# A change to a kernel

A Trainium2 kernel in raw Bass. Each change is traced through the code before it is run; then its result is given, and at the end why.

## The inputs

From the reference program:

~~~python
kernel_name = 'mk_pixart_seq_d1_seqx_r4_4d4d7d'
~~~

The reference program's inputs, by name, type and shape:

~~~text
x: float32 [4, 1024, 256]
cond_1024: float32 [4, 256]
ctx_768: float32 [4, 77, 192]
L0_xcond_ln1_w: float32 [256]
L0_xcond_ln1_b: float32 [256]
L0_xcond_g1_w: float32 [256, 256]
L0_xcond_g1_b: float32 [256]
L0_xcond_b1_w: float32 [256, 256]
L0_xcond_b1_b: float32 [256]
L0_xcond_ln2_w: float32 [256]
L0_xcond_ln2_b: float32 [256]
L0_xcond_g2_w: float32 [256, 256]
L0_xcond_g2_b: float32 [256]
L0_xcond_b2_w: float32 [256, 256]
L0_xcond_b2_b: float32 [256]
L0_xcond_sa_wq: float32 [256, 1024]
L0_xcond_sa_wkv: float32 [256, 2048]
L0_xcond_sa_wo: float32 [1024, 256]
L0_xcond_sa_bo: float32 [256]
L0_xcond_ca_lnc_w: float32 [192]
L0_xcond_ca_lnc_b: float32 [192]
L0_xcond_ca_wq: float32 [256, 1024]
L0_xcond_ca_wkv: float32 [192, 2048]
L0_xcond_ca_wo: float32 [1024, 256]
L0_xcond_ca_bo: float32 [256]
L0_xcond_ff_w1: float32 [256, 1024]
L0_xcond_ff_b1: float32 [1024]
L0_xcond_ff_w2: float32 [1024, 256]
L0_xcond_ff_b2: float32 [256]
~~~

## The kernel

This version passes the check below. Parts that the changes do not touch are left out, as marked.

~~~python
from contextlib import ExitStack
import numpy as np
import concourse.bass as bass
from concourse import mybir
F32 = mybir.dt.float32
F16 = mybir.dt.float16
ALU = mybir.AluOpType
ACT = mybir.ActivationFunctionType
AX_X = mybir.AxisListType.X
P = 128
B, N, D = 4, 1024, 256
M, DC = 77, 192
H, DH = 16, 64
MID = H * DH
HID = 4 * D
PAIRS = H // 2
TT = N // P
KD = D // P
KM = MID // P
HALF = N // 2
DH2 = 2 * DH
EPS = 1e-5
WS = 64.0
MS = 64.0
def clear_semaphores(nc, sems):
    nc.all_engine_barrier()
    nc.clear_and_free_semaphores(sems)
    nc.all_engine_barrier()
def prepare(nc, tag, consts, x_src, cond, norm, weights, xT_hi, xT_lo, context=None):
    lnw, lnb, gw, gb, bw, bb = norm
    with ExitStack() as ctx:
        def sb(name, shape, dt=F32):
            return ctx.enter_context(nc.sbuf_tensor(f"{tag}_{name}", shape, dt))
        sems = []
        ctx.callback(clear_semaphores, nc, sems)
# ... lines 36 to 72 stand in the diff
        s_wlo = sem("s_wlo")
# ... lines 74 to 84 stand in the diff
            crow = sb("crow", [M, 2, DC])
            s_c = sem("s_c")
            s_cn = sem("s_cn")
# ... lines 88 to 275 stand in the diff
    return (j >> 3) & (B - 1), bass.ds((j & (PAIRS - 1)) * P, P)
def split_product(pe, out, k_tiles, lhs, rhs, lhs_at, rhs_at, start=True, stop=True):
    terms = [(k, a, b) for k in k_tiles for a, b in ((0, 0), (1, 0), (0, 1))]
    for i, (k, a, b) in enumerate(terms):
        ins = pe.matmul(out, lhs[a][lhs_at(k)], rhs[b][rhs_at(k)], start=(start and i == 0),
                        stop=(stop and i == len(terms) - 1))
    return ins
def output_projection(pe, o_hi, o_lo, wo, ps_y, s_y, s_yr, b, s_ot, parts):
    o, last = (o_hi, o_lo), KM - 1
    def product(t, ks, start, stop):
        ts = slice(t * P, (t + 1) * P)
        return split_product(pe, ps_y[t % 4], ks, o, wo, lambda k: (slice(None), k, ts),
                             lambda k: (slice(None), k, slice(None)), start, stop)
    pe.wait_ge(s_ot, 1 + parts * (KM * b + last))
    for t in range(4):
        product(t, range(last), True, False)
    for t in range(4):
        if t == 0:
            pe.wait_ge(s_ot, 1 + parts * (KM * b + last) + 1)
        product(t, (last,), False, True).then_inc(s_y, 1)
# ... lines 296 to 299 left out
def self_attention(nc, consts, x_src, x_dst, bo, xT, wq, wk, wv, wo):
# ... lines 301 to 305 left out
    with ExitStack() as ctx:
        def sb(name, shape, dt=F32):
            return ctx.enter_context(nc.sbuf_tensor(f"sa_{name}", shape, dt))
        def ps(name, shape):
            return ctx.enter_context(nc.psum_tensor(f"sa_{name}", shape, F32))
        def sem(name):
            return ctx.enter_context(nc.semaphore(f"sa_{name}"))
# ... lines 313 to 327 left out
        xr = sb("xr", [P, TT, D])
        bo_row = sb("bo_row", [P, 1, D])
# ... lines 330 to 334 left out
        ps_turn = [ps(f"ps_turn{i}", [P, HALF]) for i in range(2)]
        ps_y = [ps_s[i // 2][:, i % 2 * HALF:i % 2 * HALF + D] for i in range(4)]
        s_init = sem("s_init")
        s_bo = sem("s_bo")
        s_x = sem("s_x")
        s_xb = sem("s_xb")
# ... lines 341 to 345 left out
        s_hi = sem("s_hi")
        s_lo = sem("s_lo")
# ... lines 348 to 372 left out
        block = ctx.enter_context(nc.Block())
        x_v = x_src.rearrange("b (t p) d -> b p t d", p=P)
        y_v = x_dst.rearrange("b (t p) d -> b p t d", p=P)
        @block.sync
        def _(sp):
# ... lines 378 to 382 left out
            def stack(j, par):
                for i in range(2):
                    sp.wait_ge(s_hi, 2 * j + i + 1)
# ... lines 386 to 390 left out
                    sp.wait_ge(s_lo, 2 * j + i + 1)
                    for x in range(2):
                        dst = (k_hl[DH:P], q_lm[0:DH])[i]
                        sp.dma_start(dst[:, par, x, :], lo[DH * x:DH * x + DH, i, :]).then_inc(s_stack[i], 16)
            sp.dma_start(bo_row[:, 0, :], bo.partition_broadcast(P)).then_inc(s_bo, 16)
# ... lines 396 to 399 left out
            for b in range(B):
                if b >= 1:
                    sp.wait_ge(s_out, 16 * b)
                sp.dma_start(xr[:], x_v[b]).then_inc(s_x, 16)
# ... lines 404 to 415 left out
        @block.gpsimd
        def _(pool):
            def rotate(j, i, table):
                pool.wait_ge(s_swap[i], 32 * j + 32)
                if table == 0:
                    pool.tensor_tensor(raw[:, i, :], raw[:, i, :], ropeC[:, :], ALU.mult).then_inc(s_cos, 1)
                else:
                    pool.tensor_tensor(swp[:, i, :], swp[:, i, :], ropeS[:, :], ALU.mult).then_inc(s_sin, 1)
            def low(j, i):
                pool.wait_ge(s_hi, 2 * j + i + 1)
                pool.wait_ge(s_stack[i], 96 * j)
                pool.tensor_tensor(lo[:, i, :], raw[:, i, :], hi[:, i, :], ALU.subtract).then_inc(s_lo, 1)
            def add_probs(g, kt):
# ... lines 429 to 434 left out
                pool.tensor_tensor(acc[:, 0, :], before, probs[:, kt % 2, 0, :], ALU.add).then_inc(s_acc0, 1)
# ... lines 436 to 448 left out
        def _(pe):
            def project(j, first):
                b, cols = pair_at(j)
# ... lines 452 to 461 left out
            def project_v(j):
                b, cols = pair_at(j)
# ... lines 464 to 487 left out
            def scores(par, x, kt, c):
                cs, ks = slice(c * HALF, (c + 1) * HALF), slice(kt * P, (kt + 1) * P)
                pe.matmul(ps_s[x][:, cs], k_hl[:, par, x, ks], q_hh[:, par, x, cs], start=True, stop=False)
                return pe.matmul(ps_s[x][:, cs], k_h1[:, par, x, ks], q_lm[:, par, x, cs], start=False, stop=True)
            def values(par, kt, c):
                cs = slice(c * HALF, (c + 1) * HALF)
# ... lines 494 to 565 left out
        def _(act):
# ... lines 567 to 713 left out
def project_context(nc, consts, cT, wk, wv, k_hh, k_lo, v_all):
    ropeC, ropeS = consts["ropeC"], consts["ropeS"]
    PH = PAIRS // 2
    with ExitStack() as ctx:
        def sb(name, shape, dt=F32):
            return ctx.enter_context(nc.sbuf_tensor(f"cv_{name}", shape, dt))
        sems = []
        ctx.callback(clear_semaphores, nc, sems)
        def sem(name):
            sems.append(nc.alloc_semaphore(f"cv_{name}"))
            return sems[-1]
# ... lines 725 to 738 left out
        s_hi = sem("s_hi")
        s_lo = sem("s_lo")
        s_stack = sem("s_stack")
        block = ctx.enter_context(nc.Block())
# ... lines 743 to 745 left out
        def _(sp):
            for n in range(2):
                sp.wait_ge(s_k_r, PH * (n + 1))
                sp.dma_start(swp[0:P:2, half(n)], raw[1:P:2, half(n)]).then_inc(s_swap[n], 16)
                sp.dma_start(swp[1:P:2, half(n)], raw[0:P:2, half(n)]).then_inc(s_swap[n], 16)
            for n in range(2):
                sp.wait_ge(s_hi, n + 1)
                for x in range(2):
                    for dst in (k_hh[0:DH], k_hh[DH:P]):
                        sp.dma_start(dst[:, half(n), x], hi[DH * x:DH * x + DH, half(n)]).then_inc(s_stack, 16)
                sp.wait_ge(s_lo, n + 1)
                for x in range(2):
                    sp.dma_start(k_lo[:, half(n), x], lo[DH * x:DH * x + DH, half(n)]).then_inc(s_stack, 16)
            sp.wait_ge(s_stack, 16 * 12)
        @block.tensor
        def _(pe):
            for pair in range(PAIRS):
                split_product(pe, banks[pair][:, 0:B * M].rearrange("p (b m) -> p b m", m=M), range(KD), wk, cT,
                              lambda k: (slice(None), k, slice(pair * P, (pair + 1) * P)),
                              lambda k: (slice(None), slice(None), k, slice(0, M))).then_inc(s_k_w, 1)
            for n in range(2 * B):
                b, cs = n // 2, slice(n % 2 * HALF, (n % 2 + 1) * HALF)
                pe.wait_ge(s_k_r, n + 1)
                split_product(pe, banks[n][0:M, :], range(KD), cT, wv, lambda k: (slice(None), b, k, slice(0, M)),
                              lambda k: (slice(None), k, cs)).then_inc(s_v_w, 1)
        @block.scalar
        def _(act):
            for pair in range(PAIRS):
                act.wait_ge(s_k_w, pair + 1)
                act.activation(raw[:, pair], banks[pair][:, 0:B * M].rearrange("p (b m) -> p b m", m=M), ACT.Copy,
                               scale=1.0 / WS).then_inc(s_k_r, 1)
            for n in range(2 * B):
                act.wait_ge(s_v_w, n + 1)
                act.activation(v_all[:, n // 2, n % 2 * HALF:(n % 2 + 1) * HALF], banks[n][0:M, :], ACT.Copy,
                               scale=1.0 / WS).then_inc(s_v_r, 1)
                if n in (1, 5):
                    i = n // 4
                    act.wait_ge(s_rot, i + 1)
                    act.activation(hi[:, half(i)], rot[:, half(i)], ACT.Copy).then_inc(s_hi, 1)
        @block.vector
        def _(dve):
            def rows(buffer, n):
                return buffer[:, half(n)].rearrange("p a b m -> p (a b) m")
            def table(rope):
                return rope[:, 0:M].rearrange("p (a m) -> p a m", a=1).broadcast_to([P, PH * B, M])
            for n in range(2):
                dve.wait_ge(s_k_r, PH * (n + 1))
                dve.tensor_tensor(rows(rot, n), rows(raw, n), table(ropeC), ALU.mult).then_inc(s_cos, 1)
            for n in range(2):
                dve.wait_ge(s_swap[n], 32)
                dve.tensor_tensor(rows(swp, n), rows(swp, n), table(ropeS), ALU.mult).then_inc(s_sin, 1)
                dve.wait_ge(s_cos, n + 1)
                dve.wait_ge(s_sin, n + 1)
                dve.tensor_tensor(rows(rot, n), rows(rot, n), rows(swp, n), ALU.add).then_inc(s_rot, 1)
            for n in range(2):
                dve.wait_ge(s_hi, n + 1)
                dve.tensor_tensor(rows(lo, n), rows(rot, n), rows(hi, n), ALU.subtract).then_inc(s_lo, 1)
def cross_attention(nc, consts, x_src, x_dst, bo, xT, k_hh, k_lo, v_all, wq, wo):
    ropeC, ropeS = consts["ropeC"], consts["ropeS"]
    with ExitStack() as ctx:
        def sb(name, shape, dt=F32):
            return ctx.enter_context(nc.sbuf_tensor(f"ca_{name}", shape, dt))
        def ps(name, shape):
            return ctx.enter_context(nc.psum_tensor(f"ca_{name}", shape, F32))
        def sem(name):
            return ctx.enter_context(nc.semaphore(f"ca_{name}"))
# ... lines 812 to 818 left out
        ident = sb("ident", [P, P])
# ... lines 820 to 835 left out
        s_x = sem("s_x")
        s_xb = sem("s_xb")
# ... lines 838 to 842 left out
        s_hi = sem("s_hi")
        s_lo = sem("s_lo")
# ... lines 845 to 863 left out
        block = ctx.enter_context(nc.Block())
        x_v = x_src.rearrange("b (t p) d -> b p t d", p=P)
        y_v = x_dst.rearrange("b (t p) d -> b p t d", p=P)
        @block.sync
        def _(sp):
# ... lines 869 to 902 left out
        def _(pool):
            def rotate(j, par, used=None):
                if used is not None:
                    pool.wait_ge(s_lo, used)
                pool.wait_ge(s_q_r, 2 * j + 2)
                pool.tensor_tensor(rot[:, par, :], raw[:, par, :], ropeC[:, :], ALU.mult).then_inc(s_cos, 1)
                pool.wait_ge(s_swap[par], 32 * (j >> 1) + 32)
                pool.tensor_tensor(swp[:, par, :], swp[:, par, :], ropeS[:, :], ALU.mult).then_inc(s_sin, 1)
            def normalise(j, par):
                pool.wait_ge(s_inv, 2 * j + 2)
                pool.tensor_tensor(e[:, par, 1], e[:, par, 1],
                                   inv[:, par, 1, :].rearrange("p (t a) -> p t a", a=1).broadcast_to([P, TT, M]),
                                   ALU.mult).then_inc(s_prob1, 1)
            def pick_values(j, par):
                b, cols = pair_at(j)
                pool.tensor_copy(v_pair[:, par, :], v_all[:, b, cols]).then_inc(s_v, 1)
            rotate(0, 0)
            rotate(1, 1)
            rotate(2, 0, 1)
            pick_values(0, 0)
            with pool.Fori(0, B * PAIRS // 2) as gg:
                for par in range(2):
                    g = gg * 2 + par
                    normalise(g, par)
                    pool.wait_ge(s_pv, 1 + g)
                    pick_values(g + 1, 1 - par)
                    rotate(g + 3, 1 - par, g + 2)
        @block.tensor
        def _(pe):
            def project(j, c):
                b, cols = pair_at(j)
                split_product(pe, ps_turn[c][:, :], range(KD), wq, xT, lambda k: (slice(None), k, cols),
                              lambda k: (slice(None), b, k, slice(c * HALF, (c + 1) * HALF))).then_inc(s_q_w, 1)
# ... lines 936 to 943 left out
            def transposes(par, x):
                for t in range(TT):
                    ins = pe.transpose(ps_pt[0:M, t * P:(t + 1) * P], e[:, par, x, t, :], ident[:, :])
# ... lines 947 to 958 left out
            def values(g, par):
# ... lines 960 to 962 left out
                for c in range(2):
                    for x in range(2):
                        cs = slice(c * HALF, (c + 1) * HALF)
                        ins = pe.matmul(ps_o[DH * x:DH * x + DH, cs], v_pair[:, par, DH * x:DH * x + DH],
                                        pT[:, x, cs], start=True, stop=True)
# ... lines 968 to 996 left out
        @block.scalar
        def _(act):
            def evacuate(j, par, c):
                act.wait_ge(s_q_w, 2 * j + c + 1)
                act.activation(raw[:, par, c * HALF:(c + 1) * HALF], ps_turn[c][:, :], ACT.Copy,
                               scale=1.0 / WS).then_inc(s_q_r, 1)
            def high(j, par):
                act.wait_ge(s_rot, j + 1)
                act.activation(hi[:], rot[:, par, :], ACT.Copy).then_inc(s_hi, 1)
            def exponentials(j, par, x):
                act.wait_ge(s_sc_r, 2 * j + x + 1)
                act.activation(e[:, par, x], e[:, par, x], ACT.Exp, scale=float(DH) ** -0.5).then_inc(s_e, 1)
            def untranspose(g, x):
                act.wait_ge(s_pt_w, 2 * g + x + 1)
                act.activation(pT[:, x, :], ps_pt[0:M, :], ACT.Copy).then_inc(s_pt_r, 1)
# ... lines 1012 to 1016 left out
            act.wait_ge(s_lo, 1)
# ... lines 1018 to 1023 left out
            def split_output(g, p):
                act.wait_ge(s_pv, 1 + g + 1)
                act.activation(o_hi[:, p, :], ps_o[:], ACT.Copy).then_inc(s_ohi, 1)
            def iteration(g, p, par, first=False):
# ... lines 1028 to 1033 left out
                act.wait_ge(s_lo, g + 2)
# ... lines 1035 to 1046 left out
        @block.vector
        def _(dve):
            def rotated(j, par):
                dve.wait_ge(s_sin, j + 1)
                dve.wait_ge(s_cos, j + 1)
                dve.tensor_tensor(rot[:, par, :], rot[:, par, :], swp[:, par, :], ALU.add).then_inc(s_rot, 1)
            def low(j, par):
                dve.wait_ge(s_hi, j + 1)
                dve.tensor_tensor(lo[:], rot[:, par, :], hi[:], ALU.subtract).then_inc(s_lo, 1)
            def shift(j, par, x):
                dve.wait_ge(s_sc_w, 2 * j + x + 1)
                dve.reduce_max(mx[:, x, :], ps_sc[:, :, 0:M], AX_X).then_inc(s_mx, 1)
                dve.wait_ge(s_mx, 2 * j + x + 1)
                dve.tensor_tensor(e[:, par, x], ps_sc[:, :, 0:M],
                                  mx[:, x, :].rearrange("p (t a) -> p t a", a=1).broadcast_to([P, TT, M]),
                                  ALU.subtract).then_inc(s_sc_r, 1)
            def totals(j, par, x):
# ... lines 1064 to 1066 left out
                dve.reciprocal(inv[:, par, x, :], total[:, x, :]).then_inc(s_inv, 1)
                if x == 0:
                    dve.wait_ge(s_inv, 2 * j + 1)
                    dve.tensor_tensor(e[:, par, 0], e[:, par, 0],
                                      inv[:, par, 0, :].rearrange("p (t a) -> p t a", a=1).broadcast_to([P, TT, M]),
                                      ALU.mult).then_inc(s_prob0, 1)
            dve.sem_inc(s_ot, 1)
            dve.sem_inc(s_yr, 1)
            for j in range(2):
                rotated(j, j)
                if j == 1:
                    dve.wait_ge(s_stack[0], 64)
                low(j, j)
            shift(0, 0, 0)
            shift(0, 0, 1)
            totals(0, 0, 0)
            dve.wait_ge(s_bo, 16)
            def split_output(g, p):
                dve.wait_ge(s_ohi, g + 1)
                dve.tensor_tensor(o_lo[:, p, :], ps_o[:], o_hi[:, p, :], ALU.subtract).then_inc(s_ot, 1)
            def iteration(g, p, par, first=False):
                shift(g + 1, 1 - par, 0)
                rotated(g + 2, par)
                totals(g, par, 1)
                if not first:
# ... lines 1092 to 1099 stand in the diff
                iteration(b * PAIRS, 0, 0, first=True)
                with dve.Fori(0, PAIRS // 2 - 1) as pp:
                    iteration(b * PAIRS + pp * 2 + 1, pp * 2 + 1, 1)
                    iteration(b * PAIRS + pp * 2 + 2, pp * 2 + 2, 0)
                iteration(b * PAIRS + PAIRS - 1, PAIRS - 1, 1)
                split_output(b * PAIRS + PAIRS - 1, PAIRS - 1)
                dve.wait_ge(s_xb, b + 1)
                for t in range(TT):
                    dve.wait_ge(s_y, TT * b + t + 1)
                    dve.scalar_tensor_tensor(out=xr[:, t, :], in0=ps_y[t % 4], scalar=1.0 / WS, in1=xr[:, t, :],
                                             op0=ALU.mult, op1=ALU.add).then_inc(s_yr, 1)
def feed_forward(nc, tag, x_src, x_dst, b1, b2, xT, w1, w2):
    with ExitStack() as ctx:
        def sb(name, shape, dt=F32):
            return ctx.enter_context(nc.sbuf_tensor(f"{tag}_{name}", shape, dt))
        def sem(name):
            return ctx.enter_context(nc.semaphore(f"{tag}_{name}"))
        hid = sb("hid", [P, 2, N])
        h_hi = sb("h_hi", [P, KM, N], F16)
        h_lo = sb("h_lo", [P, KM, N], F16)
        xr = sb("xr", [P, 2, TT, D])
        b1_col = sb("b1_col", [P, KM])
        b2_row = sb("b2_row", [P, 1, D])
        ps_h = [ctx.enter_context(nc.psum_tensor(f"{tag}_ps_h{i}", [P, N], F32)) for i in range(2)]
        ps_y = [ctx.enter_context(nc.psum_tensor(f"{tag}_ps_y{i}", [P, HALF], F32)) for i in range(4)]
        s_b = sem("s_b")
        s_x = [sem("s_x0"), sem("s_x1")]
        s_xb = sem("s_xb")
        s_h = sem("s_h")
        s_g = sem("s_g")
        s_hi = sem("s_hi")
        s_lo = sem("s_lo")
# ... lines 1132 to 1134 left out
        block = ctx.enter_context(nc.Block())
        x_v = x_src.rearrange("b (t p) d -> b p t d", p=P)
        y_v = x_dst.rearrange("b (t p) d -> b p t d", p=P)
        @block.sync
        def _(sp):
            sp.dma_start(b1_col[:], b1.rearrange("(k p) -> p k", p=P),
                         allow_slow_non_contiguous=True).then_inc(s_b, 16)
            sp.dma_start(b2_row[:, 0, :], b2.partition_broadcast(P)).then_inc(s_b, 16)
            sp.dma_start(xr[:, 0], x_v[0]).then_inc(s_x[0], 16)
            for b in range(B):
                if b + 1 < B:
                    if b >= 1:
                        sp.wait_ge(s_out, 16 * b)
                    sp.dma_start(xr[:, 1 - b % 2], x_v[b + 1]).then_inc(s_x[1 - b % 2], 16)
                sp.wait_ge(s_yr, 1 + TT * b + TT)
                sp.dma_start(y_v[b], xr[:, b % 2]).then_inc(s_out, 16)
            sp.wait_ge(s_out, 16 * B)
        @block.tensor
        def _(pe):
            with pe.Fori(0, B) as b:
                for m in range(KM):
                    n = KM * b + m
                    if m >= 2:
                        pe.wait_ge(s_g, 1 + n - 1)
                    else:
                        pe.wait_ge(s_g, 1 + KM * b)
                    for c in range(2):
                        cs, ms = slice(c * HALF, (c + 1) * HALF), slice(m * P, (m + 1) * P)
                        ins = split_product(pe, ps_h[m % 2][:, cs], range(KD), w1, xT, lambda k, ms=ms: (slice(None), k, ms),
                                            lambda k, cs=cs: (slice(None), b, k, cs))
                    ins.then_inc(s_h, 1)
                pe.wait_ge(s_yr, 1 + TT * b)
                output_projection(pe, h_hi, h_lo, w2, [t[:, 0:D] for t in ps_y], s_y, s_yr, b, s_lo, 1)
        @block.scalar
        def _(act):
            act.sem_inc(s_g, 1)
            act.wait_ge(s_b, 32)
            with act.Fori(0, B) as b:
                for m in range(KM):
                    act.wait_ge(s_h, KM * b + m + 1)
                    if m >= 2:
                        act.wait_ge(s_lo, 1 + KM * b + m - 1)
                    act.activation(hid[:, m % 2, :], ps_h[m % 2][:, :], ACT.Gelu, bias=b1_col[:, m:m + 1],
                                   scale=1.0 / WS).then_inc(s_g, 1)
        @block.vector
        def _(dve):
            dve.sem_inc(s_yr, 1)
            dve.sem_inc(s_lo, 1)
            dve.wait_ge(s_b, 32)
            with dve.Fori(0, B // 2) as bb:
                for par in range(2):
                    b = bb * 2 + par
                    dve.wait_ge(s_x[par], 16 * bb + 16)
                    dve.tensor_tensor(xr[:, par], xr[:, par], b2_row[:].broadcast_to([P, TT, D]),
                                      ALU.add).then_inc(s_xb, 1)
                    for m in range(KM):
                        n = KM * b + m + 1
                        dve.wait_ge(s_g, 1 + n)
                        dve.tensor_copy(h_hi[:, m, :], hid[:, m % 2, :]).then_inc(s_hi, 1)
                        dve.wait_ge(s_hi, n)
                        dve.tensor_tensor(h_lo[:, m, :], hid[:, m % 2, :], h_hi[:, m, :],
                                          ALU.subtract).then_inc(s_lo, 1)
                    dve.wait_ge(s_xb, b + 1)
                    for t in range(TT):
                        dve.wait_ge(s_y, TT * b + t + 1)
                        dve.scalar_tensor_tensor(out=xr[:, par, t, :], in0=ps_y[t % 4][:, 0:D], scalar=1.0 / WS,
                                                 in1=xr[:, par, t, :], op0=ALU.mult, op1=ALU.add).then_inc(s_yr, 1)
def load_constants(nc, consts, cosines, sines):
    with ExitStack() as ctx:
        ident = ctx.enter_context(nc.sbuf_tensor("const_ident", [P, P], F32))
        s_load = ctx.enter_context(nc.semaphore("const_load"))
        s_made = ctx.enter_context(nc.semaphore("const_made"))
        block = ctx.enter_context(nc.Block())
        @block.sync
        def _(sp):
            sp.dma_start(ident[:], consts["identity"]).then_inc(s_load, 16)
            sp.dma_start(consts["ropeC"][:], cosines).then_inc(s_load, 16)
            sp.dma_start(consts["ropeS"][:], sines).then_inc(s_load, 16)
            sp.wait_ge(s_load, 48)
        @block.vector
        def _(dve):
            dve.memset(consts["ones32"][:], 1.0).then_inc(s_made, 1)
            dve.wait_ge(s_load, 48)
            dve.tensor_copy(consts["ident16"][:], ident[:]).then_inc(s_made, 1)
def program(nc, a, identity, cosines, sines, out):
    with ExitStack() as top:
        def keep(name, shape, dt=F32):
            return top.enter_context(nc.sbuf_tensor(name, shape, dt))
        consts = {"identity": identity, "ident16": keep("ident16", [P, P], F16),
                  "ropeC": keep("ropeC", [P, N]), "ropeS": keep("ropeS", [P, N]), "ones32": keep("ones32", [P, DH])}
        x1 = nc.dram_tensor("x_after_self", (B, N, D), F32, kind="Internal").ap()
        x2 = nc.dram_tensor("x_after_cross", (B, N, D), F32, kind="Internal").ap()
        xT = (keep("xT_hi", [P, B, KD, N], F16), keep("xT_lo", [P, B, KD, N], F16))
        load_constants(nc, consts, cosines, sines)
        def units(src, pair, width):
            hi, lo = pair
            rows = src.shape[0]
            if width == N:
                return [(src[k * P:min(rows, (k + 1) * P), :], hi[:, k, :], lo[:, k, :]) for k in range(-(-rows // P))]
            n = N // width
            return [(src[k * P:(k + n) * P, :].rearrange("(k p) n -> p k n", p=P),
                     hi[:, k:k + n, :].rearrange("p k n -> p (k n)"), lo[:, k:k + n, :].rearrange("p k n -> p (k n)"))
                    for k in range(0, rows // P, n)]
        def split_pair(ctx, name, k, width):
            return tuple(ctx.enter_context(nc.sbuf_tensor(f"{name}_{part}", [P, k, width], F16)) for part in ("hi", "lo"))
        norm1 = [a[n] for n in ("ln1_w", "ln1_b", "g1_w", "g1_b", "b1_w", "b1_b")]
        norm2 = [a[n] for n in ("ln2_w", "ln2_b", "g2_w", "g2_b", "b2_w", "b2_b")]
        for tag, src in (("sa", a["x"]), ("ca", x1)):
            with ExitStack() as ctx:
                wq, wo = split_pair(ctx, f"{tag}_wq", KD, MID), split_pair(ctx, f"{tag}_wo", KM, D)
# ... lines 1245 to 1251 left out
                else:
                    cT = tuple(ctx.enter_context(nc.sbuf_tensor(f"cT_{part}", [P, B, KD, M], F16))
                               for part in ("hi", "lo"))
                    prepare(nc, "cap", consts, src, a["cond_1024"], norm1, pieces, *xT,
                            context=(a["ctx_768"], a["ca_lnc_w"], a["ca_lnc_b"], *cT))
# ... lines 1257 to 1267 left out
def rope_tables():
    inv = (np.float32(1.0) / np.float32(10000.0) ** (np.arange(0, DH, 2, dtype=np.float32) / np.float32(DH)))
    ang = inv.astype(np.float32)[:, None] * np.arange(N, dtype=np.float32)[None, :]
    rows = np.arange(P) % DH // 2
# ... lines 1272 to 1287 left out
~~~

## The check

Each version is built for the chip and then run in the instruction-level simulator with its race detector on. The run must end, and the outputs must be finite and agree with the reference within bounds. A version can fail by a data race, a semaphore race, a deadlock, NaN or inf, wrong values, a read of memory that it has not written, or a refusal by the build. The simulator fills memory that was never written with NaN and refuses most reads of bytes that still belong to an earlier tile. The race detector takes semaphore waits and drains, with what follows from them, as order. Queue order serves between TensorE's matmuls and transposes, except in the row-tile case below; on another engine it does not order a compute instruction's write after an earlier compute instruction's read, whatever the distance. It also counts as data races, when nothing orders them, two engines on one PSUM bank and 32-partition quadrant, reads included; two matmuls from different row tiles of one tiling mode into one bank and quadrant; and two Pool instructions in which different Q7 cores both read or both write the same 16 partitions, the cores being counted from each operand's start partition. A wait on an engine's compute instruction covers its earlier compute instructions. Most reads of SBUF or PSUM bytes last written under another tensor's name are refused, padding included.

## Change 1, to the kernel above

~~~diff
--- before.py
+++ after.py
@@ -36,37 +36,30 @@
         def sem(name):
             sems.append(nc.alloc_semaphore(f"{tag}_{name}"))
             return sems[-1]
-        short = [n for n, w in enumerate(weights) if w[0].shape[0] < P]
-        units = weights
-        staged = sb("staged", [P, len(units), N])
+        staged = sb("staged", [P, len(weights), N])
         xs = sb("xs", [P, B, TT, D])
-        xh = sb("xh", [P, 2, TT, D])
-        rows = sb("rows", [P, 4, D])
+        xn = sb("xn", [P, 4, HALF])
+        cols = sb("cols", [P, 4, KD])
         condT = sb("condT", [P, KD, B])
-        cond_wide = sb("cond_wide", [P, KD, B, P])
         gates = sb("gates", [P, 2, KD, D])
-        ones = sb("ones", [P, P])
         ident = sb("ident", [P, P])
-        gam = sb("gam", [P, B, D])
-        bet = sb("bet", [P, B, D])
-        tmp = sb("tmp", [P, B, 2, D])
-        tiles = B * TT
-        cols = tiles + (B if context is not None else 0)
-        stats = sb("stats", [P, cols, 6])
-        mv = sb("mv", [P, cols, 2])
-        var = sb("var", [P, cols])
-        root = sb("root", [P, cols])
-        rstd = sb("rstd", [P, cols])
-        newton = sb("newton", [P, cols])
-        ps_gate = [ctx.enter_context(nc.psum_tensor(f"{tag}_gate{i}", [P, 2, D], F32)) for i in range(4)]
+        tmp = sb("tmp", [P, 2, KD, B])
+        gam = sb("gam", [P, KD, B])
+        bet = sb("bet", [P, KD, B])
+        groups = B + (context is not None)
+        stats = sb("stats", [P, groups, TT, 6])
+        mv = sb("mv", [P, groups, TT, 2])
+        var = sb("var", [P, groups, TT])
+        root = sb("root", [P, groups, TT])
+        rstd = sb("rstd", [P, groups, TT])
+        newton = sb("newton", [P, groups, TT])
+        shift = sb("shift", [P, B, TT])
+        ps_gate = ctx.enter_context(nc.psum_tensor(f"{tag}_gate", [P, 2, KD, B], F32))
         ps_t = [ctx.enter_context(nc.psum_tensor(f"{tag}_t{i}", [P, HALF], F32)) for i in range(4)]
         s_ident = sem("s_ident")
         s_par = sem("s_par")
         s_w = sem("s_w")
         s_x = [sem(f"s_x{b}") for b in range(B)]
-        s_ones = sem("s_ones")
-        s_zero = sem("s_zero")
-        s_wide = sem("s_wide")
         s_gate = sem("s_gate")
         s_tab = sem("s_tab")
         s_whi = sem("s_whi")
@@ -74,11 +67,13 @@
         s_stat = sem("s_stat")
         s_root = sem("s_root")
         s_xc = sem("s_xc")
+        s_tr = sem("s_tr")
         s_xn = sem("s_xn")
-        s_xb = sem("s_xb")
-        s_tr = sem("s_tr")
         s_hi = sem("s_hi")
         s_lo = sem("s_lo")
+        VARIANCE, STEPS = 3, 8
+        order = [0, 1, 2, B, 3] if context is not None else [0, 1, 2, 3]
+        first_w = [0, 0] + [len(weights) * n // (B - 1) for n in range(1, B)]
         if context is not None:
             c_src, c_w, c_b, cT_hi, cT_lo = context
             cs = sb("cs", [M, B, DC])
@@ -88,188 +83,197 @@
             s_ct = sem("s_ct")
             s_chi = sem("s_chi")
             s_clo = sem("s_clo")
-            c_parts = [(k, (P, DC - P)[k], ps_gate[k].rearrange("p a d -> p (a d)")[0:(P, DC - P)[k], 0:B * M])
-                       for k in range(2)]
+            ps_c = [ctx.enter_context(nc.psum_tensor(f"{tag}_c{k}", [P, HALF], F32)) for k in range(2)]
+            c_parts = [(k, rows, ps_c[k][0:rows, 0:B * M]) for k, rows in enumerate((P, DC - P))]
         block = ctx.enter_context(nc.Block())
         @block.sync
         def _(sp):
             x_v = x_src.rearrange("b (t p) d -> b p t d", p=P)
+            sp.dma_start(xs[:, 0], x_v[0]).then_inc(s_x[0], 16)
             sp.dma_start(ident[:], consts["identity"]).then_inc(s_ident, 16)
-            sp.dma_start(xs[:, 0], x_v[0]).then_inc(s_x[0], 16)
             for k in range(KD):
                 sp.dma_start(condT[:, k, :], cond[:, k * P:(k + 1) * P].rearrange("b p -> p b"),
                              allow_slow_non_contiguous=True).then_inc(s_par, 16)
             for i, w in enumerate((gw, bw)):
                 sp.dma_start(gates[:, i], w.rearrange("(k p) n -> p k n", p=P)).then_inc(s_par, 16)
             for i, v in enumerate((lnw, lnb, gb, bb)):
-                sp.dma_start(rows[:, i, :], v.partition_broadcast(P)).then_inc(s_par, 16)
+                sp.dma_start(cols[:, i, :], v.rearrange("(k p) -> p k", p=P),
+                             allow_slow_non_contiguous=True).then_inc(s_par, 16)
             for b in range(1, B):
                 sp.dma_start(xs[:, b], x_v[b]).then_inc(s_x[b], 16)
             if context is not None:
                 sp.dma_start(cs[:], c_src.rearrange("b m d -> m b d")).then_inc(s_c, 16)
                 sp.dma_start(crow[:, 0, :], c_w.partition_broadcast(M)).then_inc(s_c, 16)
                 sp.dma_start(crow[:, 1, :], c_b.partition_broadcast(M)).then_inc(s_c, 16)
-            if short:
-                sp.wait_ge(s_zero, 1)
-            for n, (src, _, _) in enumerate(units):
+            for n, (src, _, _) in enumerate(weights):
                 dst = staged[0:src.shape[0], n, :]
                 if len(src.shape) == 3:
                     dst = dst.rearrange("p (a b) -> p a b", b=src.shape[2])
                 sp.dma_start(dst, src).then_inc(s_w, 16)
         @block.gpsimd
         def _(pool):
-            if context is not None:
-                pool.memset(mv[:, tiles:cols, :], 1.0)
-            pool.memset(ones[:], 1.0).then_inc(s_ones, 1)
-            for n in short:
-                ins = pool.memset(staged[:, n, :], 0.0)
-            if short:
-                ins.then_inc(s_zero, 1)
-            pool.wait_ge(s_tab, 5 * B)
-            for b in range(B):
-                pool.wait_ge(s_xn, b + 1)
-                pool.tensor_tensor(xh[:, b % 2], xh[:, b % 2], bet[:, b:b + 1, :].broadcast_to([P, TT, D]),
-                                   ALU.add).then_inc(s_xb, 1)
-        @block.scalar
-        def _(act):
-            act.wait_ge(s_stat, 3)
-            act.activation(root[:], var[:], ACT.Sqrt).then_inc(s_root, 1)
-            act.wait_ge(s_w, 16 * len(units))
-            for n in range(len(units)):
-                if context is not None and n == len(units) // 2:
-                    for k, rows_k, src in c_parts:
-                        act.wait_ge(s_ct, k + 1)
-                        act.activation(cT_hi[0:rows_k, :, k, :], src.rearrange("p (b m) -> p b m", m=M),
-                                       ACT.Copy).then_inc(s_chi, 1)
-                act.activation(units[n][1], staged[:, n, :], ACT.Copy, scale=WS).then_inc(s_whi, 1)
             for b in range(B):
                 for n in range(4):
                     k, h = n // 2, n % 2
-                    act.wait_ge(s_tr, 4 * b + n + 1)
-                    act.activation(xT_hi[:, b, k, h * HALF:(h + 1) * HALF], ps_t[n][:, :],
-                                   ACT.Copy).then_inc(s_hi, 1)
+                    pool.wait_ge(s_hi, 4 * b + n + 1)
+                    pool.tensor_tensor(xT_lo[:, b, k, h * HALF:(h + 1) * HALF], xn[:, n, :],
+                                       xT_hi[:, b, k, h * HALF:(h + 1) * HALF], ALU.subtract).then_inc(s_lo, 1)
+        @block.scalar
+        def _(act):
+            def deviations(i):
+                group, rows = order[i], M if order[i] == B else P
+                act.wait_ge(s_stat, STEPS * i + VARIANCE)
+                act.activation(root[0:rows, group, :], var[0:rows, group, :], ACT.Sqrt).then_inc(s_root, 1)
+            def normalise(b):
+                act.wait_ge(s_stat, STEPS * (order.index(b) + 1))
+                for t in range(TT):
+                    ins = act.activation(xs[:, b, t, :], xs[:, b, t, :], ACT.Identity, bias=shift[:, b, t:t + 1],
+                                         scale=rstd[:, b, t:t + 1])
+                ins.then_inc(s_xc, 1)
+            deviations(0)
+            normalise(0)
+            for b in range(B):
+                if b + 1 < B:
+                    deviations(order.index(b + 1))
+                    normalise(b + 1)
+                if context is not None and b == 1:
+                    deviations(order.index(B))
+                if context is not None and b == 2:
+                    for k, rows, src in c_parts:
+                        act.wait_ge(s_ct, k + 1)
+                        act.activation(cT_hi[0:rows, :, k, :], src.rearrange("p (b m) -> p b m", m=M),
+                                       ACT.Copy).then_inc(s_chi, 1)
+                for n in range(4):
+                    k, h = n // 2, n % 2
+                    act.wait_ge(s_xn, 4 * b + n + 1)
+                    act.activation(xT_hi[:, b, k, h * HALF:(h + 1) * HALF], xn[:, n, :], ACT.Copy).then_inc(s_hi, 1)
+                if b == 1:
+                    act.wait_ge(s_w, 16 * len(weights))
+                for src, w_hi, _, n in ((*w, n) for n, w in enumerate(weights) if first_w[b] <= n < first_w[b + 1]):
+                    rows = min(P, src.shape[0])
+                    act.activation(w_hi[0:rows], staged[0:rows, n, :], ACT.Copy, scale=WS).then_inc(s_whi, 1)
         @block.tensor
         def _(pe):
+            pe.wait_ge(s_par, 16 * 8)
+            for i in range(2):
+                for m in range(KD):
+                    for k in range(KD):
+                        ins = pe.matmul(ps_gate[:, i, m, :], gates[:, i, k, m * P:(m + 1) * P], condT[:, k, :],
+                                        start=(k == 0), stop=(k == KD - 1))
+            ins.then_inc(s_gate, 1)
             pe.wait_ge(s_ident, 16)
-            if context is not None:
-                pe.wait_ge(s_cn, 3)
-                for k, rows_k, dst in c_parts:
-                    for b in range(B):
-                        ins = pe.transpose(dst[:, b * M:(b + 1) * M], cs[:, b, k * P:k * P + rows_k], ident[0:M, 0:M])
-                    ins.then_inc(s_ct, 1)
-                pe.wait_ge(s_clo, 2)
-            pe.wait_ge(s_par, 16 * 8)
-            pe.wait_ge(s_wide, 1)
             for b in range(B):
-                for i in range(2):
-                    for k in range(KD):
-                        ins = pe.matmul(ps_gate[b][:, i, :], cond_wide[:, k, b, :], gates[:, i, k, :],
-                                        start=(k == 0), stop=(k == KD - 1))
-                ins.then_inc(s_gate, 1)
-            for b in range(B):
-                pe.wait_ge(s_xb, b + 1)
+                pe.wait_ge(s_xc, b + 1)
                 for n in range(4):
                     k, h = n // 2, n % 2
                     if b >= 1:
-                        pe.wait_ge(s_lo, 4 * (b - 1) + n + 1)
+                        pe.wait_ge(s_xn, 4 * (b - 1) + n + 1)
                     for q in range(4):
-                        ins = pe.transpose(ps_t[n][:, q * P:(q + 1) * P], xh[:, b % 2, 4 * h + q, k * P:(k + 1) * P],
+                        ins = pe.transpose(ps_t[n][:, q * P:(q + 1) * P], xs[:, b, 4 * h + q, k * P:(k + 1) * P],
                                            ident[:, :])
                     ins.then_inc(s_tr, 1)
+                if context is not None and b == 2:
+                    pe.wait_ge(s_cn, 3)
+                    for k, rows, dst in c_parts:
+                        for c in range(B):
+                            ins = pe.transpose(dst[:, c * M:(c + 1) * M], cs[:, c, k * P:k * P + rows], ident[0:M, 0:M])
+                        ins.then_inc(s_ct, 1)
         @block.vector
         def _(dve):
+            def variances(i, source, tiles, rows):
+                group = order[i]
+                for t in range(tiles):
+                    ins = dve.bn_stats(stats[0:rows, group, t, :], source[:, group % B, t, :] if group < B
+                                       else source[:, t, :])
+                ins.then_inc(s_stat, 1)
+                dve.wait_ge(s_stat, STEPS * i + 1)
+                for t in range(tiles):
+                    ins = dve.bn_aggr(mv[0:rows, group, t, :], stats[0:rows, group, t, :])
+                ins.then_inc(s_stat, 1)
+                dve.wait_ge(s_stat, STEPS * i + 2)
+                dve.tensor_scalar(var[0:rows, group, 0:tiles], mv[0:rows, group, 0:tiles, 1], EPS, None,
+                                  ALU.add).then_inc(s_stat, 1)
+            def reciprocals(i, tiles, rows):
+                group = order[i]
+                at = (slice(0, rows), group, slice(0, tiles))
+                dve.wait_ge(s_root, i + 1)
+                dve.reciprocal(rstd[at], root[at]).then_inc(s_stat, 1)
+                dve.wait_ge(s_stat, STEPS * i + 4)
+                dve.tensor_tensor(newton[at], rstd[at], rstd[at], ALU.mult).then_inc(s_stat, 1)
+                dve.wait_ge(s_stat, STEPS * i + 5)
+                dve.scalar_tensor_tensor(out=newton[at], in0=newton[at], scalar=-0.5, in1=var[at], op0=ALU.mult,
+                                         op1=ALU.mult).then_inc(s_stat, 1)
+                dve.wait_ge(s_stat, STEPS * i + 6)
+                ins = dve.scalar_tensor_tensor(out=rstd[at], in0=newton[at], scalar=1.5, in1=rstd[at], op0=ALU.add,
+                                               op1=ALU.mult)
+                if group == B:
+                    ins.then_inc(s_stat, 2)
+                    return
+                ins.then_inc(s_stat, 1)
+                dve.wait_ge(s_stat, STEPS * i + 7)
+                dve.scalar_tensor_tensor(out=shift[:, group, :], in0=mv[:, group, :, 0], scalar=-1.0, in1=rstd[at],
+                                         op0=ALU.mult, op1=ALU.mult).then_inc(s_stat, 1)
+            def tables():
+                def wide(i, n):
+                    return cols[:, i:i + n, :].rearrange("p i (k a) -> p (i k) a", a=1).broadcast_to([P, n * KD, B])
+                dve.wait_ge(s_gate, 1)
+                dve.tensor_tensor(tmp.rearrange("p i k b -> p (i k) b"), ps_gate.rearrange("p i k b -> p (i k) b"),
+                                  wide(2, 2), ALU.add).then_inc(s_tab, 1)
+                dve.wait_ge(s_tab, 1)
+                for i, dst in enumerate((gam, bet)):
+                    dve.scalar_tensor_tensor(out=dst[:], in0=tmp[:, 0], scalar=1.0, in1=wide(i, 1), op0=ALU.add,
+                                             op1=ALU.mult).then_inc(s_tab, 1)
+                dve.wait_ge(s_tab, 3)
+                dve.tensor_tensor(bet[:], bet[:], tmp[:, 1], ALU.add).then_inc(s_tab, 1)
+                dve.wait_ge(s_tab, 4)
+            def context_norm():
+                dve.wait_ge(s_c, 48)
+                variances(order.index(B), cs, B, M)
+                reciprocals(order.index(B), B, M)
+                dve.wait_ge(s_stat, STEPS * (order.index(B) + 1))
+                for b in range(B):
+                    ins = dve.tensor_scalar(cs[:, b, :], cs[:, b, :], mv[0:M, B, b, 0:1], rstd[0:M, B, b:b + 1],
+                                            ALU.subtract, ALU.mult)
+                ins.then_inc(s_cn, 1)
+                for i, op in enumerate((ALU.mult, ALU.add)):
+                    dve.wait_ge(s_cn, i + 1)
+                    dve.tensor_tensor(cs[:], cs[:], crow[:, i:i + 1, :].broadcast_to([M, B, DC]), op).then_inc(s_cn, 1)
             if context is not None:
                 dve.memset(cT_hi[DC - P:P, :, 1, :], 0.0)
                 dve.memset(cT_lo[DC - P:P, :, 1, :], 0.0)
-            dve.wait_ge(s_par, 16 * 8)
-            dve.wait_ge(s_ones, 1)
-            for k in range(KD):
-                for b in range(B):
-                    ins = dve.tensor_scalar(cond_wide[:, k, b, :], ones[:, :], condT[:, k, b:b + 1], None, ALU.mult)
-            ins.then_inc(s_wide, 1)
+            for n, (src, w_hi, w_lo) in enumerate(weights):
+                if src.shape[0] < P:
+                    dve.memset(w_hi[src.shape[0]:P], 0.0)
+                    dve.memset(w_lo[src.shape[0]:P], 0.0)
+            dve.wait_ge(s_x[0], 16)
+            variances(0, xs, TT, P)
+            reciprocals(0, TT, P)
             for b in range(B):
-                dve.wait_ge(s_x[b], 16)
-                for t in range(TT):
-                    ins = dve.bn_stats(stats[:, b * TT + t, :], xs[:, b, t, :])
-            if context is not None:
-                dve.wait_ge(s_c, 48)
-                for b in range(B):
-                    ins = dve.bn_stats(stats[0:M, tiles + b, :], cs[:, b, :])
-            ins.then_inc(s_stat, 1)
-            dve.wait_ge(s_stat, 1)
-            for n in range(cols):
-                rows_n = P if n < tiles else M
-                ins = dve.bn_aggr(mv[0:rows_n, n, :], stats[0:rows_n, n, :])
-            ins.then_inc(s_stat, 1)
-            dve.wait_ge(s_stat, 2)
-            dve.tensor_scalar(var[:], mv[:, :, 1], EPS, None, ALU.add).then_inc(s_stat, 1)
-            dve.wait_ge(s_root, 1)
-            dve.reciprocal(rstd[:], root[:]).then_inc(s_stat, 1)
-            dve.wait_ge(s_stat, 4)
-            dve.tensor_tensor(newton[:], rstd[:], rstd[:], ALU.mult).then_inc(s_stat, 1)
-            dve.wait_ge(s_stat, 5)
-            dve.scalar_tensor_tensor(out=newton[:], in0=newton[:], scalar=-0.5, in1=var[:], op0=ALU.mult,
-                                     op1=ALU.mult).then_inc(s_stat, 1)
-            dve.wait_ge(s_stat, 6)
-            dve.scalar_tensor_tensor(out=rstd[:], in0=newton[:], scalar=1.5, in1=rstd[:], op0=ALU.add,
-                                     op1=ALU.mult).then_inc(s_stat, 1)
-            dve.wait_ge(s_stat, 7)
-            if context is not None:
-                for b in range(B):
-                    n = tiles + b
-                    ins = dve.tensor_scalar(cs[:, b, :], cs[:, b, :], mv[0:M, n, 0:1], rstd[0:M, n:n + 1],
-                                            ALU.subtract, ALU.mult)
-                ins.then_inc(s_cn, 1)
-                dve.wait_ge(s_cn, 1)
-                dve.tensor_tensor(cs[:], cs[:], crow[:, 0:1, :].broadcast_to([M, B, DC]), ALU.mult).then_inc(s_cn, 1)
-                dve.wait_ge(s_cn, 2)
-                dve.tensor_tensor(cs[:], cs[:], crow[:, 1:2, :].broadcast_to([M, B, DC]), ALU.add).then_inc(s_cn, 1)
-            def tokens(b):
-                if b >= 2:
-                    dve.wait_ge(s_tr, 4 * (b - 1))
-                for t in range(TT):
-                    n = b * TT + t
-                    ins = dve.tensor_scalar(xh[:, b % 2, t, :], xs[:, b, t, :], mv[:, n, 0:1], rstd[:, n:n + 1],
-                                            ALU.subtract, ALU.mult)
-                ins.then_inc(s_xc, 1)
-                dve.wait_ge(s_xc, b + 1)
+                if b + 1 < B:
+                    dve.wait_ge(s_x[b + 1], 16)
+                    variances(order.index(b + 1), xs, TT, P)
+                    reciprocals(order.index(b + 1), TT, P)
                 if b == 0:
-                    dve.wait_ge(s_tab, 5 * B)
-                dve.tensor_tensor(xh[:, b % 2], xh[:, b % 2], gam[:, b:b + 1, :].broadcast_to([P, TT, D]),
-                                  ALU.mult).then_inc(s_xn, 1)
-            def tokens_lo(b):
+                    tables()
+                if context is not None and b == 1:
+                    context_norm()
                 for n in range(4):
-                    k, h = n // 2, n % 2
-                    dve.wait_ge(s_hi, 4 * b + n + 1)
-                    dve.tensor_tensor(xT_lo[:, b, k, h * HALF:(h + 1) * HALF], ps_t[n][:, :],
-                                      xT_hi[:, b, k, h * HALF:(h + 1) * HALF], ALU.subtract).then_inc(s_lo, 1)
-            if context is not None:
-                for k, rows_k, src in c_parts:
-                    dve.wait_ge(s_chi, k + 1)
-                    dve.tensor_tensor(cT_lo[0:rows_k, :, k, :], src.rearrange("p (b m) -> p b m", m=M),
-                                      cT_hi[0:rows_k, :, k, :], ALU.subtract).then_inc(s_clo, 1)
-            for b in range(B):
-                dve.wait_ge(s_gate, b + 1)
-                for i in range(2):
-                    dve.tensor_tensor(tmp[:, b, i, :], ps_gate[b][:, i, :], rows[:, 2 + i, :], ALU.add).then_inc(s_tab, 1)
-            for b in range(B):
-                dve.wait_ge(s_tab, 2 * b + 2)
-                for i, dst in enumerate((gam, bet)):
-                    dve.scalar_tensor_tensor(out=dst[:, b, :], in0=tmp[:, b, 0, :], scalar=1.0, in1=rows[:, i, :],
-                                             op0=ALU.add, op1=ALU.mult).then_inc(s_tab, 1)
-            for b in range(B):
-                dve.wait_ge(s_tab, 2 * B + 2 * b + 2)
-                dve.tensor_tensor(bet[:, b, :], bet[:, b, :], tmp[:, b, 1, :], ALU.add).then_inc(s_tab, 1)
-            for b in range(B):
-                tokens(b)
-                for n in range(b * len(units) // B, (b + 1) * len(units) // B):
+                    dve.wait_ge(s_tr, 4 * b + n + 1)
+                    if b >= 1:
+                        dve.wait_ge(s_lo, 4 * (b - 1) + n + 1)
+                    dve.tensor_scalar(xn[:, n, :], ps_t[n][:, :], gam[:, n // 2, b:b + 1], bet[:, n // 2, b:b + 1],
+                                      ALU.mult, ALU.add).then_inc(s_xn, 1)
+                if context is not None and b == 2:
+                    for k, rows, src in c_parts:
+                        dve.wait_ge(s_chi, k + 1)
+                        dve.tensor_tensor(cT_lo[0:rows, :, k, :], src.rearrange("p (b m) -> p b m", m=M),
+                                          cT_hi[0:rows, :, k, :], ALU.subtract).then_inc(s_clo, 1)
+                for n in range(first_w[b], first_w[b + 1]):
+                    src, w_hi, w_lo = weights[n]
+                    rows = min(P, src.shape[0])
                     dve.wait_ge(s_whi, n + 1)
-                    _, w_hi, w_lo = units[n]
-                    dve.scalar_tensor_tensor(out=w_lo, in0=staged[:, n, :], scalar=WS, in1=w_hi, op0=ALU.mult,
-                                             op1=ALU.subtract).then_inc(s_wlo, 1)
-                if b >= 1:
-                    tokens_lo(b - 1)
-            tokens_lo(B - 1)
+                    dve.scalar_tensor_tensor(out=w_lo[0:rows], in0=staged[0:rows, n, :], scalar=WS,
+                                             in1=w_hi[0:rows], op0=ALU.mult, op1=ALU.subtract).then_inc(s_wlo, 1)
 def pair_at(j):
     if isinstance(j, int):
         return j // PAIRS % B, bass.ds(j % PAIRS * P, P)
@@ -1092,8 +1096,8 @@
                     split_output(g - 1, p - 1)
                 dve.wait_ge(s_stack[1 - par], 64 * (((g + 1) >> 1) + 1))
                 low(g + 2, par)
+                shift(g + 1, 1 - par, 1)
                 totals(g + 1, 1 - par, 0)
-                shift(g + 1, 1 - par, 1)
             with dve.Fori(0, B) as b:
                 dve.wait_ge(s_x, 16 * b + 16)
                 dve.tensor_tensor(xr[:], xr[:], bo_row[:].broadcast_to([P, TT, D]), ALU.add).then_inc(s_xb, 1)
~~~

### Trace

1. The hunks, in order.
- Setup: drops `units`, `xh`, `rows`, `cond_wide`, `ones`, `s_ones`, `s_zero`, `s_wide` and `s_xb`. Adds `xn`, `cols`, `shift` and a single `ps_gate` [P,2,KD,B]. `stats`, `mv`, `var`, `root`, `rstd` and `newton` become [P, groups, TT(,·)].
- Constants: `VARIANCE, STEPS = 3, 8`, plus `order` and `first_w`. The context gets its own `ps_c` tensors.
- Sync: the x load comes first, and the parameter vectors go to `cols`.
- Pool: only computes `xT_lo`. The memsets of `mv`, `ones` and `staged` are gone.
- Scalar: per-group Sqrt, in-place normalisation of `xs`, `cT_hi`, `xT_hi`, `w_hi`.
- Tensor: gate matmuls, transposes of `xs`, then context transposes.
- Vector: per-group statistics, tables, context norm, `xn`, `cT_lo`, `w_lo`.
- Cross attention: `shift(g+1,1-par,1)` moves before `totals(g+1,1-par,0)`.

2. Parameter counts. Two condT loads, two gate loads and four cols loads make 8 × 16 = 128, equal to `pe.wait_ge(s_par, 16 * 8)`. Vector reads `cols` in `tables()` after `s_gate` 1, which the PE raises after that wait. This closes.

3. Gate algebra. Lhs `gates[:, i, k, m*P:(m+1)*P]` with rhs condT [P,B] gives [P,B] for output feature m. All four (i,m) groups share one bank, but each closes before the next starts, so a later `first_mm` clears only the bits of finished sums. `gam` is (1+t0)·lnw, and `bet` is (1+t0)·lnb+t1 after `s_tab` 3. Reads of `gam` and `bet` come after `s_tab` 4. The values are right.

4. PSUM size. Gate, 4 `ps_t` and 2 `ps_c` make 7 banks if each takes one, out of 8. `ps_gate` is only 64 bytes per partition. Whether the builder rounds it up to a bank is not printed, so no finding rests on it.

5. Does `s_stat` count correctly? Variances add 3. Reciprocals add 4th, 5th, 6th, 7th and the shift 8th, so 8 per ordinary group. The context group adds three, then three, then `ins.then_inc(s_stat, 2)`: also 8. For order [0,1,2,4,3] the thresholds of group 3 are 35 and 40, which agree.

6. Deadlock among Scalar, Vector and PE? First trip: Vector does group 0 to 3, Scalar's `deviations(0)` raises root 1, Vector reaches 8, and `normalise(0)` raises `s_xc` 1. At b=1 Scalar runs `deviations` of index 2, `normalise(2)` at 24, then index 3 at 27. Vector issues index 2 and then `context_norm`, which waits `s_root` 4 after producing 27. It proceeds. At b=2 Scalar waits 35, then 40, then `s_ct`. The PE needs `s_cn` 3, raised at Vector's b=1. At b=3 nothing new is needed. `first_w` is [0,0,L/3,2L/3,L] (floored), and Scalar and Vector use the same ranges. No cycle.

7. `xn` reuse. Vector overwrites slice n at b≥1 after `s_lo` 4(b-1)+n+1. Pool raises that after `s_hi`, so Scalar's read is covered too. `ps_t[n]` is rewritten by the PE after `s_xn` 4(b-1)+n+1, and Vector is its only reader. Both are ordered.

8. `xs` in place. Scalar's Identity writes each slice after `s_stat` 8(i+1), which is later than Vector's bn_stats reads. PE reads after `s_xc`. The bias and scale are [P,1] fp32 operands. Legal and ordered.

9. Removed Pool memsets. `staged` rows above a short weight are no longer read: Scalar and Vector use `[0:rows]`, and Vector memsets the remainder of `w_hi` and `w_lo`. `mv` rows above M for the context group were filled with 1.0. Now Vector reads `mv[0:rows, ...]` with rows = M. The partition side closes.

10. Does the free side close as well? The context group is called as `variances(order.index(B), cs, B, M)`, so tiles = B = 4 and rows = 77. The variance write is `dve.tensor_scalar(var[0:rows, group, 0:tiles], ...)`, that is var[0:77, 4, 0:4]. The tensor is `var = sb("var", [P, groups, TT])` with TT = 8. Scalar's reader is `act.activation(root[0:rows, group, :], var[0:rows, group, :], ACT.Sqrt)`, which spans var[0:77, 4, 0:8].

11. Who writes var[0:77, 4, 4:8]? The other groups write indices 0 to 3 with tiles = 8. Group 4 writes only columns 0:4. No memset of `var` is left or added. So four fp32 columns, 16 bytes per partition on 77 partitions, are read with no writer under the name `cap_var`. They are either NaN fill or bytes that an earlier tensor of the self-attention phase left, and the check refuses such a read.

12. Could the read be skipped? `prepare(nc, "cap", ..., context=(...))` is printed, so `context is not None` holds and `deviations(order.index(B))` runs at b=1 on every schedule. The wait at 27 supplies only columns 0:4. `reciprocals` uses `slice(0, tiles)`, so columns 4:8 of `root` never reach an output; the bad access is the Sqrt's read itself. For groups 0 to 3 the same line reads 8 written columns, so a call without context meets no such hole.

13. Context path otherwise. The PE writes `ps_c[k]`, Scalar reads after `s_ct` k+1, and Vector reads after `s_chi` k+1, so no two engines hold the bank at once. `cT_hi` rows 64:128 of k=1 are memset by Vector, and the activation writes rows 0:64. Disjoint.

14. Cross-attention swap. `s_mx` and `s_sc_r` keep their order, since shift x=1 still follows shift x=0 of g+1. `s_inv` keeps its order as well. Shift x=1 needs `s_sc_w` 2(g+1)+2. Whether the PE issues those scores before something needing prob0 of g+1 is in left-out lines. The prologue has the same shift, shift, totals order. Undecided, and it runs after the second prepare anyway.

15. Weighing. The certain fault is Scalar's Sqrt over eight columns of the context group where four were written. It is met in the cap prepare, ahead of the swapped cross-attention lines. The expected failure is a refused read of unwritten or foreign bytes. A NaN report is the nearer alternative, since the fill is NaN and Sqrt would carry it into `root`.

Verdict before the run: it reads memory that it has not written, or goes out of bounds (chance of passing: 5 in 100).

### Result

The version read memory that it had not written, or went out of bounds.

~~~text
RuntimeError: Attempt to read data for sbuf tensor cap_var (id: 79) accessed memory that's potentially conflicting with
  - sa_acc (line 312, 
~~~

## Trying a fix

Steps 10 and 11 found this: `cap_var` (id 79) is `var`, whose unwritten context columns hold bytes of `sa_acc`, a self-attention tensor reported at line 312; the message is cut there. The Sqrt in `deviations` must cover only the `B` columns that `variances` writes.

~~~diff
--- before.py
+++ after.py
@@ -122,7 +122,8 @@
         def _(act):
             def deviations(i):
-                group, rows = order[i], M if order[i] == B else P
+                group, rows, tiles = (B, M, B) if order[i] == B else (order[i], P, TT)
                 act.wait_ge(s_stat, STEPS * i + VARIANCE)
-                act.activation(root[0:rows, group, :], var[0:rows, group, :], ACT.Sqrt).then_inc(s_root, 1)
+                act.activation(root[0:rows, group, 0:tiles], var[0:rows, group, 0:tiles],
+                               ACT.Sqrt).then_inc(s_root, 1)
             def normalise(b):
                 act.wait_ge(s_stat, STEPS * (order.index(b) + 1))
~~~

The context Sqrt now reads `var[0:77, 4, 0:4]`, which Vector has written by count 27, and `reciprocals` reads exactly those columns of `root`. The other groups keep eight columns, and no count or space total changes. The remaining risk is a hidden fault later: the swapped `shift` and `totals` in cross attention rest on left-out TensorE lines, though the order matches the prologue's. Chance of passing: 84 in 100.

The patched version passed the check.

The pass confirms the cause: with the context Sqrt limited to the `B` columns that `variances` writes, the refusal is gone. It also shows that the check accepts the swapped `shift` and `totals`, though not why, since TensorE's lines are left out. The patched version was not run on a chip. The patch cures the fault for the check and gives up no overlap and no part of the change; `reciprocals` already stops at `tiles`.

## Why change 1 failed

The rule comes from the check: most reads of SBUF or PSUM bytes last written under another tensor's name are refused, used or not. Before the change the context had exactly B columns in `var`, and Pool's `memset(mv[:, tiles:cols, :], 1.0)` filled the rows above M that the full-height operation read. By the code a chip's outputs would not be harmed: the stale columns' roots reach nothing. Not run.

On a chip. Only the checker objects to this; by the code and the pages no harm to the result on a chip follows (not run).

The trace in hindsight. The forecast of the trace was right, and steps 10 and 11 decided it. The counts hold on recounting: 8 × 16 = 128 for `s_par`; 3 + 3 + 2 = 8 for the context group on `s_stat`; waits at 27, 35 and 40; 1 + 4 + 2 = 7 PSUM tensors. The message settles the choice left open in step 11: an earlier tensor's bytes, not NaN fill. Step 4 left the builder's bank rounding open, and step 14 rested on left-out TensorE lines. The patched version keeps both the PSUM layout and the swap, so the check accepts them.

To carry over. When per-group statistics move into one tensor padded to the largest group, compare each reader's free-axis extent with what the smaller group writes, not only its partition rows. A bare `:` beside writers that use `0:tiles` is the place to look.
